# A change to a kernel

A Trainium2 kernel in raw Bass. Each change is traced through the code before it is run; then its result is given, and at the end why.

## The inputs

From the reference program:

~~~python
kernel_name = 'mk_xattn_ffn_d1_seqx_r8_1c531d'
~~~

The reference program's inputs, by name, type and shape:

~~~text
x: float32 [32, 128, 128]
ctx_1024: float32 [32, 128, 128]
L0_ffn_router_w: float32 [16, 128]
L0_ffn_router_bias: float32 [16]
L0_ffn_bank_mag: float32 [16, 128, 256]
L0_ffn_bank_freq: float32 [16, 128, 256]
L0_ffn_bank_phase: float32 [16, 256]
L0_ffn_bank_down: float32 [16, 256, 128]
L0_ffn_norm_w: float32 [128]
~~~

## The kernel

This version passes the check below. Parts that the changes do not touch are left out, as marked.

~~~python
from contextlib import ExitStack
import numpy as np
import concourse.bass as bass
from concourse import mybir
F32 = mybir.dt.float32
BF16 = mybir.dt.bfloat16
I32 = mybir.dt.int32
U32 = mybir.dt.uint32
ALU = mybir.AluOpType
ACT = mybir.ActivationFunctionType
AX = mybir.AxisListType
P = 128
B = 32
HEADS = 16
HEAD = P // HEADS
JH = 4
GRP = 4
NG = B // GRP
E = 16
H = 256
K = 2
TOK = B * P
ROW = 132
REG = TOK + P
NULL_ROW = E * REG
NT = TOK * K // P + E
TG = 8
PAIRS = TG // 2
NTG = NT // TG
ZEROED = 8
DROP = 1 << 20
LN_EPS, RMS_EPS = 1e-5, 1e-6
TWO_PI = 2 * np.pi
MAGIC = 1.5 * 2.0 ** 23
C_CQ, C_SQ, C_CK, C_SK, C_CAUSAL, C_IDENT, C_BEFORE, C_ONES = (P * i for i in range(8))
C_IOTA = 8 * P
C_BASE = C_IOTA + E
C_TILE = C_BASE + E
C_END = C_TILE + NT
# ... lines 40 to 45 left out
    scale = ((2.0 * pair + 0.4 * HEAD) / (1.4 * HEAD)) ** (pos / 512.0)
# ... lines 47 to 61 left out
def output_rows():
    s, b, k = np.meshgrid(np.arange(P), np.arange(B), np.arange(K), indexing="ij")
    return np.ascontiguousarray((k * TOK + b * P + s).reshape(P, B * K).astype(np.int32))
def wait(eng, sem, value):
    if not isinstance(value, int) or value > 0:
        eng.wait_ge(sem, value)
def build(nc, x, ctx_in, router_w, router_bias, bank_mag, bank_freq, bank_phase, bank_down, norm_w,
          consts, rows_of, out):
    xg = nc.dram_tensor("routed_rows", (NULL_ROW + P, ROW), F32).ap()
    yg = nc.dram_tensor("expert_outputs", (K * TOK, P), F32).ap()
# ... lines 72 to 75 left out
    with ExitStack() as st:
        def sb(name, cols, dt=F32, parts=P):
            return st.enter_context(nc.sbuf_tensor(name, [parts, cols], dt))
        def sem(name):
            return st.enter_context(nc.semaphore(name))
        cst = sb("cst", C_END)
# ... lines 82 to 85 left out
        xa = sb("xa", B * P)
        ca = sb("ca", B * P)
        rw = sb("rw", P, parts=E)
        rwT = sb("rwT", E)
        rbias = sb("rbias", E)
        nw = sb("nw", P)
        causal4 = sb("causal4", 4 * P)
        before_b = sb("before_b", P, BF16)
        ones_b = sb("ones_b", P, BF16)
        halfneg = sb("halfneg", 8)
        pad = sb("pad", ROW)
        st1, mv1, ve1, rstd1 = sb("st1", GRP * 6), sb("mv1", GRP * 2), sb("ve1", GRP), sb("rstd1", GRP)
        st2, mv2, ve2, rstd2 = sb("st2", GRP * 6), sb("mv2", GRP * 2), sb("ve2", GRP), sb("rstd2", GRP)
        xn, q1, q2, k1, k2 = (sb(n, P) for n in ("xn", "q1", "q2", "k1", "k2"))
        turned = sb("turned", 10 * 4 * P)
        qexp, kexp, vexp, qT, kT = ([turned[:, (2 * a + i) * 4 * P:(2 * a + i + 1) * 4 * P] for i in range(2)]
                                    for a in range(5))
        masked = sb("masked", 2 * HEADS * P)
        sm = [masked[:, i * HEADS * P:(i + 1) * HEADS * P] for i in range(2)]
        oT = sb("oT", P)
        xln = sb("xln", GRP * P)
        xlnT = sb("xlnT", GRP * P)
        rowb = sb("rowb", GRP * K * ROW)
# ... lines 109 to 135 left out
        ss, sse, rs3 = (sb(n, B) for n in ("ss", "sse", "rs3"))
        ps = st.enter_context(nc.psum_tensor("ps", [P, 8, 512], F32))
        S4 = [ps[:, g, :] for g in range(4)]
        PQ, PK = ps[:, 4, :], ps[:, 5, :]
        P_OT, P_X2 = ps[:, 6, 0:P], ps[:, 6, :]
        P_O, P_LG, P_POS, P_CNT = ps[:, 7, 0:P], ps[:, 7, P:P + GRP * E], ps[:, 7, 256:256 + GRP * E], ps[:, 7, 384:384 + E]
        P_XT, P_HT, P_DOWN = [ps[:, 4, 0:2 * P], ps[:, 7, 0:2 * P]], ps[:, 5, :], ps[:, 6, 0:2 * P]
        identity = cst[:, C_IDENT:C_IDENT + P]
        names = """waited consts_in x_in ctx_in w_in freq_in freq_scaled small_in phase_in tables_ready pow_ready zero_ready rw_turned rw_copied
            ln1_stats ln1_mv ln1_var ln1_rstd ln2_stats ln2_mv ln2_var ln2_rstd
            xn_done q_mul q_exp k_mul k_exp q_turned k_turned q_copied k_copied v_exp
            scores_done masked_done av_done ot_copied o_turned x2_done
            xln_done xln_turned xln_copied logits_done
            lg_done max_done maxi_done ixf_done oh_done sel_done pos_done posb_done prod_done slf_done slot_done
            row_copied row_id msum_done macc_done macc_copied rows_scattered v12_done
            cnt_done tab tab_ready wdiff wexp wk_done fills_done pad_ready
            phase_ready
            idx_copied xt_turned xt_copied mf_done abs_done relu_done tanh_done exp_done ln_done sin_done
            theta_sum turns_done theta_done hid_done h_turned h_copied down_done o_copied
# ... lines 155 to 159 left out
        def wait_apart(eng, *counts):
            for c, v in counts:
                if not isinstance(v, int) or v > 0:
                    eng.wait_ge(c, v)
                    eng.sem_inc(s["waited"], 1)
        def diag(t, outer, dims):
            return bass.AP(tensor=t.tensor, offset=t.offset, ap=[t.ap[0], [P + outer, 4]] + dims)
        def by_head(t):
            return diag(t, HEAD, [[32, 4], [1, HEAD]])
        def by_group_pairs(t):
            return diag(t, 32, [[2, 16], [1, 2]])
        def head_view(a):
            return a.rearrange("p (g j d) -> p j g d", g=4, j=JH)
        def group_pairs(a):
            return a.rearrange("p (g i two) -> p g i two", g=4, two=2)
        def swap(a):
            return a.rearrange("p (i two) -> p i two", two=2)[:, :, ::-1]
        def pairs(a):
            return a.rearrange("p (i two) -> p i two", two=2)
        def batch(t, n, width=P):
            return t[:, bass.ds(n * width, width)]
        def groups_loop(eng, body):
            body(0)
            body(1)
            with eng.Fori(2, NG - 1) as G:
                body(G)
            for G in range(NG - 1, NG + 2):
                body(G)
        def is_in(G, lo, hi):
            return not isinstance(G, int) or lo <= G < hi
        def tiles_loop(eng, body):
            for T in range(4):
                body(T, T % 2)
            with eng.Fori(2, NTG // 2) as u:
                body(u * 2, 0)
                body(u * 2 + 1, 1)
            body(NTG, 0)
            body(NTG + 1, 1)
        def table(eng, t, T, max_val):
            _, values = nc.values_load_multi_w_load_instructions(
                t[0:1, bass.ds(T * TG, TG)], engines=[eng.engine], min_val=0, max_val=max_val,
                skip_runtime_bounds_check_because="the table is made of sums of counts, and capped where it is written")
            return values
        def results_loop(eng, body):
            body(0, 0)
            body(1, 1)
            with eng.Fori(1, NG // 2) as u:
                body(u * 2, 0)
                body(u * 2 + 1, 1)
            body(NG, 0)
            body(NG + 1, 1)
        def t_in(T, lo, hi):
            return not isinstance(T, int) or lo <= T < hi
        block = st.enter_context(nc.Block())
        @block.sync
        def _(sp):
# ... lines 216 to 241 left out
            def tiles(T, par):
                if not t_in(T, 0, NTG):
                    return
                wait_apart(sp, (s["idx_copied"], T - 1), (s["xt_turned"], PAIRS * (T - 1)))
                for i, base in enumerate(table(sp, tb_i, T, NULL_ROW)):
                    sp.dma_start(xt[par][:, i * ROW:(i + 1) * ROW], xg[bass.ds(base, P), :]).then_inc(xt_in[par], 16)
# ... lines 248 to 250 left out
            def load_outputs(g, par):
                if not t_in(g, 0, NG):
                    return
                wait_apart(sp, (o12_in[par], 16 * (g - par)))
                for k, o in enumerate((o1, o2)):
                    sp.dma_start(batch(o, g, GRP * P).rearrange("p (b f) -> p b f", b=GRP),
                                 yg_v[:, k, bass.ds(g * GRP, GRP), :]).then_inc(o12_in[par], 16)
            results_loop(sp, load_outputs)
            with sp.Fori(0, NG) as g:
                wait_apart(sp, (s["out_ready"], g + 1))
                sp.dma_start(out_v[:, bass.ds(g * GRP, GRP), :],
                             batch(o1, g, GRP * P).rearrange("p (b f) -> p b f", b=GRP)).then_inc(s["out_done"], 16)
            sp.wait_ge(s["out_done"], 16 * NG)
        @block.tensor
        def _(pe):
# ... lines 266 to 268 left out
            def turn_qk(m, par):
                pe.wait_ge(s["q_exp"], m + 1)
                wait(pe, s["q_copied"], m)
                for j in range(4):
                    mm = pe.transpose(PQ[:, j * P:(j + 1) * P], qexp[par][:, j * P:(j + 1) * P], identity)
                mm.then_inc(s["q_turned"], 1)
                pe.wait_ge(s["k_exp"], m + 1)
                wait(pe, s["k_copied"], m)
                for g in range(4):
                    mm = pe.transpose(PK[:, g * P:(g + 1) * P], kexp[par][:, g * P:(g + 1) * P], identity)
                mm.then_inc(s["k_turned"], 1)
            def scores(n, par):
                pe.wait_ge(s["q_copied"], n + 1)
                pe.wait_ge(s["k_copied"], n + 1)
                for g in range(4):
                    wait(pe, s["masked_done"], 4 * n + g - 3)
                    pe.matmul(S4[g], kT[par][:, g * P:(g + 1) * P], qT[par][:, :],
                              start=True, stop=True).then_inc(s["scores_done"], 1)
            def values(n, par, turned_groups):
                pe.wait_ge(s["masked_done"], 4 * n + 4)
                pe.wait_ge(s["v_exp"], n + 1)
                wait(pe, s["ot_copied"], n)
                wait(pe, s["xln_copied"], turned_groups)
                for j in range(JH):
                    for g in range(4):
                        mm = pe.matmul(P_OT[32 * g:32 * g + 32, :], vexp[par][:, j * P + 32 * g:j * P + 32 * g + 32],
                                       sm[par][:, (4 * g + j) * P:(4 * g + j + 1) * P],
                                       start=(j == 0), stop=(j == JH - 1))
                mm.then_inc(s["av_done"], 1)
            def turn_o(n, lg_groups, pos_groups):
                pe.wait_ge(s["ot_copied"], n + 1)
                wait(pe, s["x2_done"], n)
                wait(pe, s["lg_done"], lg_groups)
                wait(pe, s["posb_done"], pos_groups)
                pe.transpose(P_O, oT[:, :], identity).then_inc(s["o_turned"], 1)
            def turn_xln(R):
                pe.wait_ge(s["xln_done"], GRP * R + GRP)
                wait(pe, s["ot_copied"], GRP * R + 6 if not isinstance(R, int) else min(GRP * R + 6, B))
                for b in range(GRP):
                    mm = pe.transpose(P_X2[:, b * P:(b + 1) * P], xln[:, b * P:(b + 1) * P], identity)
                mm.then_inc(s["xln_turned"], 1)
            def logits(R):
                pe.wait_ge(s["xln_copied"], R + 1)
                pe.wait_ge(s["x2_done"], GRP * R + 6 if not isinstance(R, int) else min(GRP * R + 6, B))
                for b in range(GRP):
                    mm = pe.matmul(P_LG[:, b * E:(b + 1) * E], xlnT[:, b * P:(b + 1) * P], rwT[:, :], start=True, stop=True)
                mm.then_inc(s["logits_done"], 1)
            def positions(R):
                pe.wait_ge(s["sel_done"], R + 1)
                pe.wait_ge(s["macc_copied"], R + 1)
                pe.wait_ge(s["x2_done"], GRP * R + 8 if not isinstance(R, int) else min(GRP * R + 8, B))
                pe.matmul(P_POS, before_b[:, :], msel[:, :], start=True, stop=False)
                for b in range(GRP - 1):
                    pe.matmul(P_POS[:, (b + 1) * E:].rearrange("p (b e) -> p b e", e=E), ones_b[:, :],
                              msel[:, b * E:(b + 1) * E].unsqueeze(1).to_broadcast([P, GRP - 1 - b, E]), start=False, stop=False)
                pe.matmul(P_POS.rearrange("p (b e) -> p b e", e=E), ones_b[:, :],
                          macc_b[:, :].unsqueeze(1).to_broadcast([P, GRP, E]), start=False, stop=True).then_inc(s["pos_done"], 1)
            pe.wait_ge(s["rw_copied"], 1)
            turn_qk(0, 0)
            def body(G):
                for i in range(GRP):
                    n = GRP * G + i
                    if is_in(G, 0, NG):
                        scores(n, i % 2)
                    if i == 3 and is_in(G, 1, NG + 1):
                        turn_xln(G - 1)
                    if is_in(G, 0, NG) and not (isinstance(G, int) and n + 1 >= B):
                        turn_qk(n + 1, (i + 1) % 2)
                    if not isinstance(G, int) or 0 <= n - 2 < B:
                        turn_o(n - 2, G - 1, G - 1 if i >= 2 else G - 2)
                    if not isinstance(G, int) or 0 <= n - 1 < B:
                        values(n - 1, (i + 1) % 2, G if i == 3 else G - 1)
                    if i == 3 and is_in(G, 1, NG + 1):
                        logits(G - 1)
                    if i == 1 and is_in(G, 2, NG + 2):
                        positions(G - 2)
            groups_loop(pe, body)
            pe.wait_ge(s["macc_copied"], NG + 1)
            pe.matmul(P_CNT, ones_b[:, :], macc_b[:, :], start=True, stop=True).then_inc(s["cnt_done"], 1)
            pe.wait_ge(s["w_in"], 32)
            pe.wait_ge(s["freq_scaled"], 1)
            pe.wait_ge(s["tab_ready"], 1)
            def turn_x(T, par, p):
                m = PAIRS * T + p
                wait(pe, s["xt_copied"], m - 1)
                for i in range(2):
                    t = 2 * p + i
                    mm = pe.transpose(P_XT[p % 2][:, i * P:(i + 1) * P], xt[par][:, t * ROW:t * ROW + P], identity)
                mm.then_inc(s["xt_turned"], 1)
            def turn_h(m, q):
                pe.wait_ge(s["hid_done"], m + 1)
                wait(pe, s["h_copied"], m)
                for c in range(4):
                    mm = pe.transpose(P_HT[:, c * P:(c + 1) * P], hb[q][:, c * P:(c + 1) * P], identity)
                mm.then_inc(s["h_turned"], 1)
            def mag_freq(m, q, experts):
                wait(pe, s["tanh_done"], m - 1)
                wait(pe, s["abs_done"], m - 1)
                wait(pe, s["relu_done"], 2 * (m - 1))
                pe.wait_ge(s["xt_copied"], m + 1)
                for i, e in enumerate(experts):
                    for c in range(2):
                        mm = pe.matmul(ps[:, 2 * q + c, i * H:(i + 1) * H], xtT[q][:, i * P:(i + 1) * P],
                                       wmf[:, bass.ds(e * (2 * H) + c * H, H)], start=True, stop=True)
                mm.then_inc(s["mf_done"], 1)
            def down(m, q, experts):
                pe.wait_ge(s["h_copied"], m + 1)
                wait(pe, s["o_copied"], m)
                for i, e in enumerate(experts):
                    for c in range(2):
                        mm = pe.matmul(P_DOWN[:, i * P:(i + 1) * P], hT[q][:, (2 * i + c) * P:(2 * i + c + 1) * P],
                                       wdn[:, bass.ds(e * (2 * P) + c * P, P)], start=(c == 0), stop=(c == 1))
                mm.then_inc(s["down_done"], 1)
            def tiles(T, par):
                first, last = t_in(T, 0, NTG), t_in(T, 2, NTG + 2)
# ... lines 384 to 403 left out
        def _(act):
            act.wait_ge(s["rw_turned"], 1)
            act.copy(rwT[:, :], P_LG[:, 0:E]).then_inc(s["rw_copied"], 1)
            def take_qk(m, par):
                act.wait_ge(s["q_turned"], m + 1)
                wait(act, s["scores_done"], 4 * (m - 1))
                act.copy(qT[par][:, :], PQ).then_inc(s["q_copied"], 1)
                act.wait_ge(s["k_turned"], m + 1)
                act.copy(kT[par][:, :], PK).then_inc(s["k_copied"], 1)
            def expand_v(m, g, par):
                act.wait_ge(s["ctx_in"], 16 * g + 16)
                wait(act, s["av_done"], m - 1)
                act.copy(by_head(vexp[par]), head_view(batch(ca, m))).then_inc(s["v_exp"], 1)
            act.wait_ge(s["zero_ready"], ZEROED)
            take_qk(0, 0)
            expand_v(0, 0, 0)
            def body(G):
                for i in range(GRP):
                    n = GRP * G + i
                    more = is_in(G, 0, NG) and not (isinstance(G, int) and n + 1 >= B)
                    if more:
                        take_qk(n + 1, (i + 1) % 2)
                    if i == 3 and is_in(G, 1, NG + 1):
                        act.wait_ge(s["xln_turned"], G)
                        wait(act, s["logits_done"], G - 1)
                        act.copy(xlnT[:, :], P_X2).then_inc(s["xln_copied"], 1)
                    if not isinstance(G, int) or 0 <= n - 1 < B:
                        act.wait_ge(s["av_done"], n)
                        wait(act, s["o_turned"], n - 1)
                        act.copy(oT[:, :], P_OT).then_inc(s["ot_copied"], 1)
                    if more:
                        expand_v(n + 1, G + (i + 1) // GRP, (i + 1) % 2)
            groups_loop(act, body)
            act.wait_ge(s["freq_in"], 16)
            freqs = wmf[:, :].rearrange("d (e m h) -> d e m h", e=E, m=2)[:, :, 1, :]
            act.activation(freqs, freqs, ACT.Copy, scale=float(1 / TWO_PI)).then_inc(s["freq_scaled"], 1)
            act.wait_ge(s["phase_in"], 16)
            act.activation(phase[:, :], phase[:, :], ACT.Copy, scale=float(1 / TWO_PI),
                           bias=float((0.1 + np.pi / 2) / TWO_PI)).then_inc(s["phase_ready"], 1)
            act.wait_ge(s["wdiff"], 1)
            act.activation(wtmp[:, :], wtmp[:, :], ACT.Exp).then_inc(s["wexp"], 1)
            def sine(T, par, p):
                m = PAIRS * T + p
                cols = slice(p * 2 * H, (p + 1) * 2 * H)
                act.wait_ge(s["theta_done"], m + 1)
                act.activation(rr[par][:, cols], rr[par][:, cols], ACT.Sin, scale=float(-TWO_PI)).then_inc(s["sin_done"], 1)
            def take_outputs(T, p):
                act.wait_ge(s["down_done"], PAIRS * T + p + 1)
                wait(act, o_scattered[p], 32 * T)
                act.copy(ob[:, 2 * p * P:(2 * p + 2) * P], P_DOWN).then_inc(s["o_copied"], 1)
            def tiles(T, par):
                act.preload_act_table_set("silu_and_others")
                for p in range(PAIRS):
# ... lines 457 to 461 left out
                    if t_in(T, 2, NTG + 2):
                        act.wait_ge(s["h_turned"], PAIRS * (T - 2) + p + 1)
                        wait(act, s["down_done"], PAIRS * (T - 2) + p - 1)
                        act.copy(hT[q][:, :], P_HT).then_inc(s["h_copied"], 1)
                    if t_in(T, 0, NTG):
                        act.wait_ge(s["mf_done"], PAIRS * T + p + 1)
# ... lines 468 to 481 left out
            def results(g, par):
                if t_in(g, 0, NG):
                    act.wait_ge(o12_in[par], 16 * (g - par) + 32)
                    for b in range(GRP):
                        n = g * GRP + b
                        act.activation(batch(o1, n), batch(o1, n), ACT.Copy, scale=wk[:, bass.ds(n, 1)]).then_inc(s["y1_done"], 1)
                if t_in(g, 1, NG + 1):
                    for b in range(GRP):
                        n = (g - 1) * GRP + b
                        act.wait_ge(s["y2_done"], n + 1)
                        act.activation(batch(o2, n), batch(o1, n), ACT.Square,
                                       accum_out=ss[:, bass.ds(n, 1)]).then_inc(s["sq_done"], 1)
            results_loop(act, results)
        @block.vector
        def _(dve):
            for t in qexp:
                dve.memset(t[:, :], 0.0).then_inc(s["zero_ready"], 1)
            dve.memset(rowb[:, :], 0.0).then_inc(s["zero_ready"], 1)
            dve.memset(macc[:, :], 0.0).then_inc(s["macc_done"], 1)
            dve.memset(macc_b[:, :], 0.0).then_inc(s["macc_copied"], 1)
# ... lines 502 to 505 left out
            dve.tensor_copy(causal4[:, :].rearrange("p (j s) -> p j s", j=4),
                            cst[:, C_CAUSAL:C_CAUSAL + P].unsqueeze(1).to_broadcast([P, 4, P])).then_inc(s["tables_ready"], 1)
            dve.tensor_copy(before_b[:, :], cst[:, C_BEFORE:C_BEFORE + P]).then_inc(s["tables_ready"], 1)
            dve.tensor_copy(ones_b[:, :], cst[:, C_ONES:C_ONES + P]).then_inc(s["tables_ready"], 1)
            def stats(xs, stt_, mv, ve, names, count):
                for b in range(GRP):
                    dve.bn_stats(stt_[:, 6 * b:6 * b + 6], xs(b)).then_inc(s[names[0]], 1)
                for b in range(GRP):
                    wait_apart(dve, (s[names[0]], GRP * count + b + 1))
                    dve.bn_aggr(mv[:, 2 * b:2 * b + 2], stt_[:, 6 * b:6 * b + 6]).then_inc(s[names[1]], 1)
                dve.wait_ge(s[names[1]], GRP * count + GRP)
                dve.tensor_scalar(ve[:, :], mv[:, 1:2 * GRP:2], LN_EPS, None, ALU.add).then_inc(s[names[2]], 1)
            def stats1(g):
                dve.wait_ge(s["x_in"], 16 * g + 16)
                stats(lambda b: batch(xa, GRP * g + b), st1, mv1, ve1, ["ln1_stats", "ln1_mv", "ln1_var"], g)
            def rotate_q(m, g, i):
                if i == 0:
                    dve.wait_ge(s["ln1_rstd"], g + 1)
                wait(dve, s["q_mul"], 2 * m)
                dve.tensor_scalar(xn[:, :], batch(xa, m), mv1[:, 2 * i:2 * i + 1], rstd1[:, i:i + 1],
                                  ALU.subtract, ALU.mult).then_inc(s["xn_done"], 1)
                wait(dve, s["q_exp"], m)
                dve.wait_ge(s["xn_done"], m + 1)
                dve.tensor_tensor(q1[:, :], xn[:, :], cst[:, C_CQ:C_CQ + P], ALU.mult).then_inc(s["q_mul"], 1)
                dve.tensor_tensor(pairs(q2[:, :]), swap(xn[:, :]), pairs(cst[:, C_SQ:C_SQ + P]), ALU.mult).then_inc(s["q_mul"], 1)
                dve.wait_ge(s["q_mul"], 2 * m + 2)
                wait(dve, s["q_turned"], m - 1)
                dve.tensor_tensor(by_head(qexp[i % 2]), head_view(q1[:, :]), head_view(q2[:, :]), ALU.add).then_inc(s["q_exp"], 1)
            stats1(0)
            dve.wait_ge(s["zero_ready"], ZEROED)
            for i in range(2):
                rotate_q(i, 0, i)
            def mask(n, par):
                wait(dve, s["av_done"], n - 1)
                for g in range(4):
                    dve.wait_ge(s["scores_done"], 4 * n + g + 1)
                    dve.tensor_tensor(sm[par][:, g * 4 * P:(g + 1) * 4 * P], S4[g], causal4[:, :],
                                      ALU.mult).then_inc(s["masked_done"], 1)
            def add_attention(n):
                dve.wait_ge(s["o_turned"], n + 1)
                dve.tensor_tensor(batch(xa, n), batch(xa, n), P_O, ALU.add).then_inc(s["x2_done"], 1)
            def stats2(R):
                dve.wait_ge(s["x2_done"], GRP * R + GRP)
                stats(lambda b: batch(xa, GRP * R + b), st2, mv2, ve2, ["ln2_stats", "ln2_mv", "ln2_var"], R)
            def normalise(R):
                dve.wait_ge(s["ln2_rstd"], R + 1)
                wait(dve, s["row_copied"], R)
                for b in range(GRP):
                    dve.tensor_scalar(xln[:, b * P:(b + 1) * P], batch(xa, GRP * R + b), mv2[:, 2 * b:2 * b + 1],
                                      rstd2[:, b:b + 1], ALU.subtract, ALU.mult).then_inc(s["xln_done"], 1)
            lg3 = lg[:, :].rearrange("p (b e) -> p b e", b=GRP)
            oh4 = oh[:, :].rearrange("p (b k e) -> p b k e", b=GRP, k=K)
            msel3 = msel[:, :].rearrange("p (b e) -> p b e", b=GRP)
            posb3 = posb[:, :].rearrange("p (b e) -> p b e", b=GRP)
            mx3 = mx8[:, :].rearrange("p (b r) -> p b r", b=GRP)
            mi3 = mi8[:, :].rearrange("p (b r) -> p b r", b=GRP)
            iota = cst[:, C_IOTA:C_IOTA + E].unsqueeze(1).unsqueeze(1)
            base = cst[:, C_BASE:C_BASE + E].unsqueeze(1)
            def take_logits(R):
                dve.wait_ge(s["logits_done"], R + 1)
                dve.tensor_tensor(lg3, P_LG.rearrange("p (b e) -> p b e", b=GRP),
                                  rbias[:, :].unsqueeze(1).to_broadcast([P, GRP, E]), ALU.add).then_inc(s["lg_done"], 1)
            def choose(R):
                wait_apart(dve, (s["lg_done"], R + 1))
# ... lines 570 to 575 left out
                dve.tensor_copy(ixf[:, :].rearrange("p (b k) -> p b k", k=K), mi3[:, :, 0:K]).then_inc(s["ixf_done"], 1)
                dve.tensor_copy(batch(v12, R, GRP * K).rearrange("p (b k) -> p b k", k=K), mx3[:, :, 0:K]).then_inc(s["v12_done"], 1)
                dve.wait_ge(s["ixf_done"], R + 1)
                dve.tensor_tensor(oh4, iota.to_broadcast([P, GRP, K, E]),
# ... lines 580 to 583 left out
            def take_positions(R):
                dve.wait_ge(s["pos_done"], R + 1)
                dve.tensor_tensor(posb3, P_POS.rearrange("p (b e) -> p b e", b=GRP), base.to_broadcast([P, GRP, E]),
                                  ALU.add).then_inc(s["posb_done"], 1)
            def place(R):
                dve.tensor_reduce(msum[:, :], msel3.rearrange("p b e -> p e b"), AX.X, ALU.add).then_inc(s["msum_done"], 1)
                dve.wait_ge(s["posb_done"], R + 1)
                dve.tensor_tensor(prod[:, :].rearrange("p (b k e) -> p b k e", b=GRP, k=K), oh4,
                                  posb3.unsqueeze(2).to_broadcast([P, GRP, K, E]), ALU.mult).then_inc(s["prod_done"], 1)
                dve.wait_ge(s["msum_done"], R + 1)
                dve.wait_ge(s["macc_done"], R + 1)
                dve.tensor_tensor(macc[:, :], macc[:, :], msum[:, :], ALU.add).then_inc(s["macc_done"], 1)
                dve.wait_ge(s["prod_done"], R + 1)
                dve.tensor_reduce(slf[:, :], prod[:, :].rearrange("p (c e) -> p c e", e=E), AX.X, ALU.add).then_inc(s["slf_done"], 1)
                dve.wait_ge(s["macc_done"], R + 2)
                dve.tensor_copy(macc_b[:, :], macc[:, :]).then_inc(s["macc_copied"], 1)
                dve.wait_ge(s["slf_done"], R + 1)
                wait(dve, s["rows_scattered"], 16 * GRP * K * R)
                dve.tensor_copy(sli[:, :], slf[:, :]).then_inc(s["slot_done"], 1)
                rows = rowb[:, :].rearrange("p (b k w) -> p b k w", b=GRP, k=K)
                dve.wait_ge(s["xln_done"], GRP * R + GRP)
                dve.tensor_copy(rows[:, :, :, 0:P], xln[:, :].rearrange("p (b f) -> p b f", b=GRP).unsqueeze(2)
                                .to_broadcast([P, GRP, K, P])).then_inc(s["row_copied"], 1)
                dve.tensor_copy(rowb[:, :].rearrange("p (c w) -> p c w", w=ROW)[:, :, P].bitcast(I32),
                                batch(rowid, R, GRP * K)).then_inc(s["row_id"], 1)
            def body(G):
                for i in range(GRP):
                    n = GRP * G + i
                    if i == 0 and is_in(G, 2, NG + 2):
                        take_logits(G - 2)
                    if i == 2 and is_in(G, 2, NG + 2):
                        take_positions(G - 2)
                    if is_in(G, 0, NG):
                        mask(n, i % 2)
                        if not (isinstance(G, int) and n + 2 >= B):
                            rotate_q(n + 2, G + (i + 2) // GRP, (i + 2) % GRP)
                    if not isinstance(G, int) or 0 <= n - 2 < B:
                        add_attention(n - 2)
                    if i == 0 and is_in(G, 2, NG + 2):
                        choose(G - 2)
                    if i == 1:
                        if is_in(G, 0, NG - 1):
                            stats1(G + 1)
                        if is_in(G, 1, NG + 1):
                            stats2(G - 1)
                    if i == 2 and is_in(G, 2, NG + 2):
                        place(G - 2)
                    if i == 2 and is_in(G, 1, NG + 1):
                        normalise(G - 1)
            groups_loop(dve, body)
            done = [0]
            def step(ins):
                done[0] += 1
                ins.then_inc(s["tab"], 1)
                dve.wait_ge(s["tab"], done[0])
            dve.wait_ge(s["cnt_done"], 1)
            step(dve.tensor_copy(cnt[:, :], P_CNT))
            step(dve.tensor_tensor(fill_f[:, :], cnt[:, :], cst[:, C_BASE:C_BASE + E], ALU.add))
# ... lines 642 to 662 left out
            dve.wait_ge(s["v12_done"], NG)
            dve.tensor_tensor(wtmp[:, :], v3[:, :, 1], v3[:, :, 0], ALU.subtract).then_inc(s["wdiff"], 1)
            dve.wait_ge(s["wexp"], 1)
            step(dve.tensor_scalar(wk[:, B:2 * B], wtmp[:, :], 1.0, None, ALU.add))
            step(dve.reciprocal(wk[:, 0:B], wk[:, B:2 * B]))
            dve.tensor_tensor(wk[:, B:2 * B], wtmp[:, :], wk[:, 0:B], ALU.mult).then_inc(s["wk_done"], 1)
            dve.wait_ge(s["phase_ready"], 1)
            dve.wait_ge(s["tab_ready"], 1)
            def hidden(m, par, p):
                cols = slice(p * 2 * H, (p + 1) * 2 * H)
                dve.wait_ge(s["sin_done"], m + 1)
                wait(dve, s["h_turned"], m - 1)
                dve.tensor_tensor(hb[p % 2][:, :], th[par][:, cols], rr[par][:, cols], ALU.mult).then_inc(s["hid_done"], 1)
            def whole_turns_off(T, par, p):
                cols = slice(p * 2 * H, (p + 1) * 2 * H)
                dve.wait_ge(s["turns_done"], PAIRS * T + p + 1)
                dve.scalar_tensor_tensor(out=rr[par][:, cols], in0=turn[p % 2][:, :], scalar=-float(MAGIC),
                                         in1=rr[par][:, cols], op0=ALU.add,
                                         op1=ALU.subtract).then_inc(s["theta_done"], 1)
            def take_x(m, q):
                dve.wait_ge(s["xt_turned"], m + 1)
                wait(dve, s["mf_done"], m - 1)
                dve.tensor_copy(xtT[q][:, :], P_XT[q]).then_inc(s["xt_copied"], 1)
# ... lines 686 to 723 left out
            def results(g, par):
                if t_in(g, 0, NG):
                    dve.wait_ge(o12_in[par], 16 * (g - par) + 32)
                    for b in range(GRP):
                        n = g * GRP + b
                        dve.wait_ge(s["y1_done"], n + 1)
                        dve.scalar_tensor_tensor(out=batch(o1, n), in0=batch(o2, n), scalar=wk[:, bass.ds(B + n, 1)],
                                                 in1=batch(o1, n), op0=ALU.mult, op1=ALU.add).then_inc(s["y2_done"], 1)
                if t_in(g, 1, NG + 1):
                    dve.wait_ge(s["sq_done"], GRP * g)
                    dve.tensor_scalar(batch(sse, g - 1, GRP), batch(ss, g - 1, GRP),
                                      1.0 / P, RMS_EPS, ALU.mult, ALU.add).then_inc(s["rms_var"], 1)
                if t_in(g, 2, NG + 2):
                    dve.wait_ge(s["rms_done"], g - 1)
                    for b in range(GRP):
                        n = (g - 2) * GRP + b
                        dve.scalar_tensor_tensor(out=batch(o1, n), in0=batch(o1, n), scalar=rs3[:, bass.ds(n, 1)],
                                                 in1=nw[:, :], op0=ALU.mult, op1=ALU.mult).then_inc(s["yn_done"], 1)
                    dve.wait_ge(s["yn_done"], GRP * (g - 1))
                    dve.tensor_tensor(batch(o1, g - 2, GRP * P), batch(o1, g - 2, GRP * P), batch(xa, g - 2, GRP * P),
# ... lines 744 to 746 left out
        def _(pool):
            for t in kexp + vexp:
                pool.memset(t, 0.0).then_inc(s["zero_ready"], 1)
            pool.memset(halfneg[:, :], -0.5).then_inc(s["pow_ready"], 1)
            pool.wait_ge(s["pow_ready"], 1)
            pool.wait_ge(s["consts_in"], 16)
            def root(var_sem, rstd_sem, out_, in_, count):
                pool.wait_ge(var_sem, count + 1)
                pool.tensor_tensor(out_, in_, halfneg[:, 0:GRP], ALU.pow).then_inc(rstd_sem, 1)
            def rotate_k(m, g, par):
                pool.wait_ge(s["ctx_in"], 16 * g + 16)
                wait(pool, s["k_exp"], m)
                pool.tensor_tensor(k1[:, :], batch(ca, m), cst[:, C_CK:C_CK + P], ALU.mult).then_inc(s["k_mul"], 1)
                pool.tensor_tensor(k2[:, :], batch(ca, m), cst[:, C_SK:C_SK + P], ALU.mult).then_inc(s["k_mul"], 1)
                pool.wait_ge(s["k_mul"], 2 * m + 2)
                wait(pool, s["k_turned"], m - 1)
                pool.tensor_tensor(by_group_pairs(kexp[par]), group_pairs(k1[:, :]), group_pairs(k2[:, :])[:, :, :, ::-1],
                                   ALU.add).then_inc(s["k_exp"], 1)
            def scatter(R, first, last):
                if first == 0:
                    wait_apart(pool, (s["slot_done"], R + 1), (s["row_copied"], R + 1), (s["row_id"], R + 1))
                for c in range(first, last):
                    pool.indirect_dma_start(xg, bass.IndirectOffsetOnAxis(ap=sli[:, c:c + 1], axis=0),
                                            rowb[:, c * ROW:(c + 1) * ROW], None,
                                            bounds_check=NULL_ROW - 1, oob_is_err=False).then_inc(s["rows_scattered"], 16)
            pool.wait_ge(s["zero_ready"], ZEROED)
            root(s["ln1_var"], s["ln1_rstd"], rstd1[:, :], ve1[:, :], 0)
            for i in range(2):
                rotate_k(i, 0, i)
            def body(G):
                for i in range(GRP):
                    n = GRP * G + i
                    if is_in(G, 0, NG) and not (isinstance(G, int) and n + 2 >= B):
                        rotate_k(n + 2, G + (i + 2) // GRP, i % 2)
                    if i == 1:
                        if is_in(G, 0, NG - 1):
                            root(s["ln1_var"], s["ln1_rstd"], rstd1[:, :], ve1[:, :], G + 1)
                        if is_in(G, 1, NG + 1):
                            root(s["ln2_var"], s["ln2_rstd"], rstd2[:, :], ve2[:, :], G - 1)
                    if is_in(G, 2, NG + 2):
                        if i == 2:
                            scatter(G - 2, 0, 4)
                        if i == 3:
                            scatter(G - 2, 4, 8)
            groups_loop(pool, body)
            def scatter_outputs(T, par, p):
                wait_apart(pool, (s["o_copied"], PAIRS * T + p + 1))
                for t in (2 * p, 2 * p + 1):
                    pool.indirect_dma_start(yg, bass.IndirectOffsetOnAxis(ap=oid[par][:, t:t + 1], axis=0),
                                            ob[:, t * P:(t + 1) * P], None,
                                            bounds_check=K * TOK - 1, oob_is_err=False).then_inc(o_scattered[p], 16)
            def tiles(T, par):
                for p in range(PAIRS):
                    if t_in(T, 1, NTG + 1):
                        m = PAIRS * (T - 1) + p
                        wait_apart(pool, (s["theta_sum"], m + 1), (s["theta_done"], m - 1))
                        pool.tensor_scalar(turn[p % 2][:, :], rr[1 - par][:, p * 2 * H:(p + 1) * 2 * H], 1.0, float(MAGIC),
                                           ALU.mult, ALU.add).then_inc(s["turns_done"], 1)
                    if p and t_in(T, 2, NTG + 2):
                        scatter_outputs(T - 2, par, p - 1)
                if t_in(T, 2, NTG + 2):
                    scatter_outputs(T - 2, par, PAIRS - 1)
                if t_in(T, 0, NTG):
                    wait_apart(pool, (xt_in[par], 64 * (T - par) + 128), *((o_scattered[p], 32 * (T - 1)) for p in range(PAIRS)))
                    pool.tensor_copy(oid[par][:, :], xt[par][:, :].rearrange("p (t w) -> p t w", w=ROW)[:, :, P].bitcast(I32)
                                     ).then_inc(s["idx_copied"], 1)
            tiles_loop(pool, tiles)
            def results(g, par):
                if t_in(g, 1, NG + 1):
                    root(s["rms_var"], s["rms_done"], batch(rs3, g - 1, GRP), batch(sse, g - 1, GRP), g - 1)
            results_loop(pool, results)
_INS = ["x", "ctx_1024", "L0_ffn_router_w", "L0_ffn_router_bias", "L0_ffn_bank_mag", "L0_ffn_bank_freq",
        "L0_ffn_bank_phase", "L0_ffn_bank_down", "L0_ffn_norm_w"]
def kernel(**inputs):
# ... lines 821 to 828 left out
    for name, a in values:
        arrays[f"in_{name}"] = a
        args.append(nc.dram_tensor(f"in_{name}", a.shape, _mybir.dt.from_np(a.dtype), kind="ExternalInput").ap())
    args.append(nc.dram_tensor("out_0", (B, P, P), _mybir.dt.float32, kind="ExternalOutput").ap())
# ... lines 833 to 836 left out
~~~

## The check

Each version is built for the chip and then run in the instruction-level simulator with its race detector on. The run must end, and the outputs must be finite and agree with the reference within bounds. A version can fail by a data race, a semaphore race, a deadlock, NaN or inf, wrong values, a read of memory that it has not written, or a refusal by the build. The simulator fills memory that was never written with NaN and refuses most reads of bytes that still belong to an earlier tile.

## Change 1, to the kernel above

~~~diff
--- before.py
+++ after.py
@@ -94,9 +94,10 @@
         ones_b = sb("ones_b", P, BF16)
         halfneg = sb("halfneg", 8)
         pad = sb("pad", ROW)
-        st1, mv1, ve1, rstd1 = sb("st1", GRP * 6), sb("mv1", GRP * 2), sb("ve1", GRP), sb("rstd1", GRP)
-        st2, mv2, ve2, rstd2 = sb("st2", GRP * 6), sb("mv2", GRP * 2), sb("ve2", GRP), sb("rstd2", GRP)
-        xn, q1, q2, k1, k2 = (sb(n, P) for n in ("xn", "q1", "q2", "k1", "k2"))
+        st1, mv1, ve1, rstd1, shift1 = sb("st1", GRP * 6), sb("mv1", GRP * 2), sb("ve1", GRP), sb("rstd1", B), sb("shift1", B)
+        st2, mv2, ve2, rstd2, shift2 = sb("st2", GRP * 6), sb("mv2", GRP * 2), sb("ve2", GRP), sb("rstd2", B), sb("shift2", B)
+        xn = [sb(f"xn{i}", P) for i in range(2)]
+        q1, q2, k1, k2 = (sb(n, P) for n in ("q1", "q2", "k1", "k2"))
         turned = sb("turned", 10 * 4 * P)
         qexp, kexp, vexp, qT, kT = ([turned[:, (2 * a + i) * 4 * P:(2 * a + i + 1) * 4 * P] for i in range(2)]
                                     for a in range(5))
@@ -142,7 +143,8 @@
         P_XT, P_HT, P_DOWN = [ps[:, 4, 0:2 * P], ps[:, 7, 0:2 * P]], ps[:, 5, :], ps[:, 6, 0:2 * P]
         identity = cst[:, C_IDENT:C_IDENT + P]
         names = """waited consts_in x_in ctx_in w_in freq_in freq_scaled small_in phase_in tables_ready pow_ready zero_ready rw_turned rw_copied
-            ln1_stats ln1_mv ln1_var ln1_rstd ln2_stats ln2_mv ln2_var ln2_rstd
+            ln1_stats ln1_mv ln1_var ln1_rstd ln1_shift ln2_stats ln2_mv ln2_var ln2_rstd ln2_shift
+            scores_zeroed
             xn_done q_mul q_exp k_mul k_exp q_turned k_turned q_copied k_copied v_exp
             scores_done masked_done av_done ot_copied o_turned x2_done
             xln_done xln_turned xln_copied logits_done
@@ -174,6 +176,8 @@
             return a.rearrange("p (g i two) -> p g i two", g=4, two=2)
         def swap(a):
             return a.rearrange("p (i two) -> p i two", two=2)[:, :, ::-1]
+        def by_query(a):
+            return a.rearrange("p (j s) -> p j s", j=JH)
         def pairs(a):
             return a.rearrange("p (i two) -> p i two", two=2)
         def batch(t, n, width=P):
@@ -282,8 +286,11 @@
                 pe.wait_ge(s["k_copied"], n + 1)
                 for g in range(4):
                     wait(pe, s["masked_done"], 4 * n + g - 3)
-                    pe.matmul(S4[g], kT[par][:, g * P:(g + 1) * P], qT[par][:, :],
-                              start=True, stop=True).then_inc(s["scores_done"], 1)
+                    for c in range(4):
+                        mm = pe.matmul(by_query(S4[g][32 * c:32 * c + 32, :])[:, :, 32 * c:],
+                                       kT[par][:, g * P + 32 * c:g * P + 32 * c + 32], by_query(qT[par])[:, :, 32 * c:],
+                                       start=True, stop=True)
+                    mm.then_inc(s["scores_done"], 1)
             def values(n, par, turned_groups):
                 pe.wait_ge(s["masked_done"], 4 * n + 4)
                 pe.wait_ge(s["v_exp"], n + 1)
@@ -324,6 +331,7 @@
                 pe.matmul(P_POS.rearrange("p (b e) -> p b e", e=E), ones_b[:, :],
                           macc_b[:, :].unsqueeze(1).to_broadcast([P, GRP, E]), start=False, stop=True).then_inc(s["pos_done"], 1)
             pe.wait_ge(s["rw_copied"], 1)
+            pe.wait_ge(s["scores_zeroed"], 4)
             turn_qk(0, 0)
             def body(G):
                 for i in range(GRP):
@@ -414,13 +422,39 @@
                 act.wait_ge(s["ctx_in"], 16 * g + 16)
                 wait(act, s["av_done"], m - 1)
                 act.copy(by_head(vexp[par]), head_view(batch(ca, m))).then_inc(s["v_exp"], 1)
+            def normalise_q(m, g, i):
+                if i == 0:
+                    act.wait_ge(s["ln1_shift"], g + 1)
+                wait(act, s["q_mul"], 2 * (m - 1))
+                act.activation(xn[i % 2][:, :], batch(xa, m), ACT.Identity, scale=rstd1[:, bass.ds(m, 1)],
+                               bias=shift1[:, bass.ds(m, 1)]).then_inc(s["xn_done"], 1)
+            def normalise(R):
+                act.wait_ge(s["ln2_shift"], R + 1)
+                for b in range(GRP):
+                    n = GRP * R + b
+                    act.activation(xln[:, b * P:(b + 1) * P], batch(xa, n), ACT.Identity, scale=rstd2[:, bass.ds(n, 1)],
+                                   bias=shift2[:, bass.ds(n, 1)]).then_inc(s["xln_done"], 1)
+            def copy_rows(R):
+                wait(act, s["rows_scattered"], 16 * GRP * K * R)
+                act.wait_ge(s["xln_done"], GRP * R + GRP)
+                rows = rowb[:, :].rearrange("p (b k w) -> p b k w", b=GRP, k=K)
+                for k in range(K):
+                    act.copy(rows[:, :, k, 0:P], xln[:, :].rearrange("p (b f) -> p b f", b=GRP)).then_inc(s["row_copied"], 1)
             act.wait_ge(s["zero_ready"], ZEROED)
+            for g in range(4):
+                act.copy(S4[g], vexp[1][:, :]).then_inc(s["scores_zeroed"], 1)
+            for i in range(2):
+                normalise_q(i, 0, i)
             take_qk(0, 0)
             expand_v(0, 0, 0)
             def body(G):
                 for i in range(GRP):
                     n = GRP * G + i
                     more = is_in(G, 0, NG) and not (isinstance(G, int) and n + 1 >= B)
+                    if is_in(G, 0, NG) and not (isinstance(G, int) and n + 2 >= B):
+                        normalise_q(n + 2, G + (i + 2) // GRP, (i + 2) % GRP)
+                    if i == 1 and is_in(G, 2, NG + 2):
+                        copy_rows(G - 2)
                     if more:
                         take_qk(n + 1, (i + 1) % 2)
                     if i == 3 and is_in(G, 1, NG + 1):
@@ -433,6 +467,8 @@
                         act.copy(oT[:, :], P_OT).then_inc(s["ot_copied"], 1)
                     if more:
                         expand_v(n + 1, G + (i + 1) // GRP, (i + 1) % 2)
+                    if i == 2 and is_in(G, 1, NG + 1):
+                        normalise(G - 1)
             groups_loop(act, body)
             act.wait_ge(s["freq_in"], 16)
             freqs = wmf[:, :].rearrange("d (e m h) -> d e m h", e=E, m=2)[:, :, 1, :]
@@ -518,23 +554,27 @@
             def stats1(g):
                 dve.wait_ge(s["x_in"], 16 * g + 16)
                 stats(lambda b: batch(xa, GRP * g + b), st1, mv1, ve1, ["ln1_stats", "ln1_mv", "ln1_var"], g)
-            def rotate_q(m, g, i):
-                if i == 0:
-                    dve.wait_ge(s["ln1_rstd"], g + 1)
-                wait(dve, s["q_mul"], 2 * m)
-                dve.tensor_scalar(xn[:, :], batch(xa, m), mv1[:, 2 * i:2 * i + 1], rstd1[:, i:i + 1],
-                                  ALU.subtract, ALU.mult).then_inc(s["xn_done"], 1)
+            def shift(mv, rstd, rstd_sem, shifts, shift_sem, g):
+                dve.wait_ge(rstd_sem, g + 1)
+                dve.scalar_tensor_tensor(out=batch(shifts, g, GRP), in0=mv[:, 0:2 * GRP:2], scalar=-1.0,
+                                         in1=batch(rstd, g, GRP), op0=ALU.mult, op1=ALU.mult).then_inc(shift_sem, 1)
+            def shift_1(g):
+                shift(mv1, rstd1, s["ln1_rstd"], shift1, s["ln1_shift"], g)
+            def shift_2(g):
+                shift(mv2, rstd2, s["ln2_rstd"], shift2, s["ln2_shift"], g)
+            def rotate_q(m, i):
                 wait(dve, s["q_exp"], m)
                 dve.wait_ge(s["xn_done"], m + 1)
-                dve.tensor_tensor(q1[:, :], xn[:, :], cst[:, C_CQ:C_CQ + P], ALU.mult).then_inc(s["q_mul"], 1)
-                dve.tensor_tensor(pairs(q2[:, :]), swap(xn[:, :]), pairs(cst[:, C_SQ:C_SQ + P]), ALU.mult).then_inc(s["q_mul"], 1)
+                dve.tensor_tensor(q1[:, :], xn[i % 2][:, :], cst[:, C_CQ:C_CQ + P], ALU.mult).then_inc(s["q_mul"], 1)
+                dve.tensor_tensor(pairs(q2[:, :]), swap(xn[i % 2][:, :]), pairs(cst[:, C_SQ:C_SQ + P]), ALU.mult).then_inc(s["q_mul"], 1)
                 dve.wait_ge(s["q_mul"], 2 * m + 2)
                 wait(dve, s["q_turned"], m - 1)
                 dve.tensor_tensor(by_head(qexp[i % 2]), head_view(q1[:, :]), head_view(q2[:, :]), ALU.add).then_inc(s["q_exp"], 1)
             stats1(0)
+            shift_1(0)
             dve.wait_ge(s["zero_ready"], ZEROED)
             for i in range(2):
-                rotate_q(i, 0, i)
+                rotate_q(i, i)
             def mask(n, par):
                 wait(dve, s["av_done"], n - 1)
                 for g in range(4):
@@ -547,12 +587,6 @@
             def stats2(R):
                 dve.wait_ge(s["x2_done"], GRP * R + GRP)
                 stats(lambda b: batch(xa, GRP * R + b), st2, mv2, ve2, ["ln2_stats", "ln2_mv", "ln2_var"], R)
-            def normalise(R):
-                dve.wait_ge(s["ln2_rstd"], R + 1)
-                wait(dve, s["row_copied"], R)
-                for b in range(GRP):
-                    dve.tensor_scalar(xln[:, b * P:(b + 1) * P], batch(xa, GRP * R + b), mv2[:, 2 * b:2 * b + 1],
-                                      rstd2[:, b:b + 1], ALU.subtract, ALU.mult).then_inc(s["xln_done"], 1)
             lg3 = lg[:, :].rearrange("p (b e) -> p b e", b=GRP)
             oh4 = oh[:, :].rearrange("p (b k e) -> p b k e", b=GRP, k=K)
             msel3 = msel[:, :].rearrange("p (b e) -> p b e", b=GRP)
@@ -600,10 +634,6 @@
                 dve.wait_ge(s["slf_done"], R + 1)
                 wait(dve, s["rows_scattered"], 16 * GRP * K * R)
                 dve.tensor_copy(sli[:, :], slf[:, :]).then_inc(s["slot_done"], 1)
-                rows = rowb[:, :].rearrange("p (b k w) -> p b k w", b=GRP, k=K)
-                dve.wait_ge(s["xln_done"], GRP * R + GRP)
-                dve.tensor_copy(rows[:, :, :, 0:P], xln[:, :].rearrange("p (b f) -> p b f", b=GRP).unsqueeze(2)
-                                .to_broadcast([P, GRP, K, P])).then_inc(s["row_copied"], 1)
                 dve.tensor_copy(rowb[:, :].rearrange("p (c w) -> p c w", w=ROW)[:, :, P].bitcast(I32),
                                 batch(rowid, R, GRP * K)).then_inc(s["row_id"], 1)
             def body(G):
@@ -613,10 +643,14 @@
                         take_logits(G - 2)
                     if i == 2 and is_in(G, 2, NG + 2):
                         take_positions(G - 2)
+                    if i == 2 and is_in(G, 0, NG - 1):
+                        shift_1(G + 1)
                     if is_in(G, 0, NG):
                         mask(n, i % 2)
+                    if i == 2 and is_in(G, 1, NG + 1):
+                        shift_2(G - 1)
                         if not (isinstance(G, int) and n + 2 >= B):
-                            rotate_q(n + 2, G + (i + 2) // GRP, (i + 2) % GRP)
+                            rotate_q(n + 2, i)
                     if not isinstance(G, int) or 0 <= n - 2 < B:
                         add_attention(n - 2)
                     if i == 0 and is_in(G, 2, NG + 2):
@@ -628,8 +662,6 @@
                             stats2(G - 1)
                     if i == 2 and is_in(G, 2, NG + 2):
                         place(G - 2)
-                    if i == 2 and is_in(G, 1, NG + 1):
-                        normalise(G - 1)
             groups_loop(dve, body)
             done = [0]
             def step(ins):
@@ -764,13 +796,13 @@
                                    ALU.add).then_inc(s["k_exp"], 1)
             def scatter(R, first, last):
                 if first == 0:
-                    wait_apart(pool, (s["slot_done"], R + 1), (s["row_copied"], R + 1), (s["row_id"], R + 1))
+                    wait_apart(pool, (s["slot_done"], R + 1), (s["row_copied"], K * R + K), (s["row_id"], R + 1))
                 for c in range(first, last):
                     pool.indirect_dma_start(xg, bass.IndirectOffsetOnAxis(ap=sli[:, c:c + 1], axis=0),
                                             rowb[:, c * ROW:(c + 1) * ROW], None,
                                             bounds_check=NULL_ROW - 1, oob_is_err=False).then_inc(s["rows_scattered"], 16)
             pool.wait_ge(s["zero_ready"], ZEROED)
-            root(s["ln1_var"], s["ln1_rstd"], rstd1[:, :], ve1[:, :], 0)
+            root(s["ln1_var"], s["ln1_rstd"], batch(rstd1, 0, GRP), ve1[:, :], 0)
             for i in range(2):
                 rotate_k(i, 0, i)
             def body(G):
@@ -780,9 +812,9 @@
                         rotate_k(n + 2, G + (i + 2) // GRP, i % 2)
                     if i == 1:
                         if is_in(G, 0, NG - 1):
-                            root(s["ln1_var"], s["ln1_rstd"], rstd1[:, :], ve1[:, :], G + 1)
+                            root(s["ln1_var"], s["ln1_rstd"], batch(rstd1, G + 1, GRP), ve1[:, :], G + 1)
                         if is_in(G, 1, NG + 1):
-                            root(s["ln2_var"], s["ln2_rstd"], rstd2[:, :], ve2[:, :], G - 1)
+                            root(s["ln2_var"], s["ln2_rstd"], batch(rstd2, G - 1, GRP), ve2[:, :], G - 1)
                     if is_in(G, 2, NG + 2):
                         if i == 2:
                             scatter(G - 2, 0, 4)
~~~

### Trace

1. The diff in order, without judgement.
 - Buffers: `rstd1` and `rstd2` widen from GRP to B columns, `shift1` and `shift2` (B columns) are new, and `xn` becomes two tiles of P columns.
 - Semaphores: `ln1_shift`, `ln2_shift` and `scores_zeroed` are added.
 - `by_query` is added as a view helper.
 - PE `scores`: one matmul per g becomes four matmuls into 32-partition strips of PSUM banks 0 to 3, with queries cut to `32 * c:`.
 - PE prologue: a wait for `scores_zeroed` >= 4.
 - ACT: `normalise_q`, `normalise` and `copy_rows` are added, with zero copies into S4 and calls in the prologue and the body.
 - DVE: `shift` is added, `rotate_q` loses its normalisation, `normalise` and the row copy are removed, and the calls in `body` are rearranged.
 - Pool: the `row_copied` threshold becomes `K * R + K`, and `root` writes into `batch(rstd, g, GRP)`.

2. Buffers and space. Each partition gains 2 x 112 B for `rstd`, 2 x 128 B for the shifts and 512 B for the second `xn`, 992 B in all. The total cannot be formed because allocation lines are left out, and the growth is small.

3. New matmuls in `scores`. Are the operands legal? For c = 3 the output is partitions 96..127 of one bank, shape [32, 4, 32]. The stationary operand is 32 columns of `kT`, and the moving operand is [128, 4, 32]. The Trainium skill's TensorE page makes the output's start partition the column tile, at 0/32/64/96. For c = 0 the free count is 4 x 128 = 512, which fits one bank. The four strips lie in different quadrants, and its PSUM page clears accumulation bits per bank and quadrant, so the four `start=True` do not disturb each other. The increment sits on the last matmul, and matmuls complete in program order.

4. Unwritten columns. Keys 32c..32c+31 skip queries below 32c, which the causal mask multiplies by zero. Who writes those bytes before `mask` reads the whole of `S4[g]`? `act.copy(S4[g], vexp[1][:, :]).then_inc(s["scores_zeroed"], 1)` writes all 512 fp32 columns of each bank. `vexp[1]` was cleared by Pool, and ACT first waits `zero_ready` >= ZEROED. PE waits `scores_zeroed` >= 4 before `turn_qk(0, 0)`. The stale half is therefore finite zero, and it stays zero because no later score writes there. This closes.

5. First normalisation. DVE runs `stats1(0)`, then `shift_1(0)` waits `ln1_rstd` >= 1. Pool's `root` for group 0 gives that after `ln1_var` >= 1, which `stats` increments. `shift` reads `mv1`, and `stats` waited `ln1_mv` >= 4 before it, so the same-engine read-after-write is covered. ACT waits `ln1_shift` >= 1, then writes `xn0` and `xn1` for m = 0 and 1, raising `xn_done` to 2. `scale` and `bias` are [128, 1] pointer operands, which the activation takes. Prologue calls `rotate_q(0, 0)` and `rotate_q(1, 1)` follow on DVE, leaving `q_mul` = 4 and `q_exp` = 2.

6. Reuse of `xn`. Does ACT overwrite `xn0` for m = 2 while DVE reads it for m = 0? `wait(act, s["q_mul"], 2 * (m - 1))` asks for 2 at m = 2, which both reads of m = 0 have given, as q1 and q2 each increment once. At m = 3 it asks for 4. Those two are ordered.

7. Rearranged DVE body. The lines after the change are:
 `if is_in(G, 0, NG):` / `mask(n, i % 2)`
 `if i == 2 and is_in(G, 1, NG + 1):` / `shift_2(G - 1)` / `if not (isinstance(G, int) and n + 2 >= B):` / `rotate_q(n + 2, i)`.
 The guard of `rotate_q` keeps its old indentation, but a new `if` now stands above it. Under which condition does `rotate_q` run? It belongs to `if i == 2 and is_in(G, 1, NG + 1)`. In `body(0)`, `is_in(0, 1, 9)` is false, so no `rotate_q` is called for any i. In later groups it would be called only at i = 2: G = 1 would call `rotate_q(8, 2)`, with m = 3 to 7 never rotated, and m = 2 neither.

8. Consequence, by hand. PE at n = 0 of `body(0)` runs `scores(0)` and then `turn_qk(1)`, which waits `q_exp` >= 2 and passes. At n = 1 it runs `scores(1)`: `q_copied` >= 2 comes from ACT's `take_qk(1)`, so `scores_done` reaches 8. Then `turn_qk(2)` executes `pe.wait_ge(s["q_exp"], m + 1)`, a wait for 3. The value is 2.

9. Can anything raise `q_exp` further? The only incrementing line is the last add in `rotate_q` on DVE. DVE finishes `mask(0)`, `mask(1)` and `stats1(1)`, then at i = 2 runs `shift_1(1)`: Pool's `rotate_k(3)` needs `k_turned` >= 2, given by `turn_qk(1)`, so `ln1_rstd` reaches 2 and this wait passes. `mask(2)` then waits `scores_done` >= 4 * 2 + 1 = 9. PE cannot reach `scores(2)` past its wait. Even were DVE to get through the rest of group 0, it would meet no `rotate_q` there.

10. The other engines. ACT at i = 1 issues `normalise_q(3)` (needs `q_mul` >= 4, met), then `take_qk(2)` waits `q_turned` >= 3, which PE never gives. Pool at i = 2 asks for `k_turned` >= 3 in `rotate_k(4)`; k is turned after the stuck q wait in the same `turn_qk(2)`, so Pool stops too. Every compute engine is waiting.

11. Remaining places, briefly. ACT makes K = 2 `row_copied` increments per group, and Pool asks for `K * R + K`, so the counts agree. `copy_rows` waits `rows_scattered` at 128 R before rewriting `rowb`. In the body, `normalise(G - 1)` is issued after `copy_rows(G - 2)` on ACT, and `turn_xln` waits `xln_done`. These lie beyond the stop.

12. Could another fault be met before it? The parts executed include steps 3 to 6 and two rounds of masks, ordered by waits in the code. `stats1(1)` overwrites `mv1` after DVE's own wait for `q_mul` >= 2 in `rotate_q(0)`, whose increments come from DVE instructions issued after `shift_1(0)` and so cover its read, and ACT reads `shift1` and `rstd1`, whose group columns are separate. No earlier race or refusal appears in the printed lines. The forecast is a hang: PE waits for `q_exp` 3, DVE for `scores_done` 9, on every schedule, because `rotate_q` was swallowed by the `i == 2` branch.

Verdict before the run: it deadlocks (chance of passing: 2 in 100).

### Result

The version deadlocked.

~~~text
DeadlockException: Deadlock detected!
simulate(): machine quiescent with 6 timeline(s) still parked — deadlock:
  Core 0: PE waits for DVE, DVE waits for PE.
  The program has branches, so an instruction said to be still to come may never run.
  Core 0: PE is stuck at I-715 (EventSemaphore, just before kernel.py:277): q_exp (Sem127) is 2 and must be >= 3. DVE I-4959 (TensorTensor, kernel.py:572) would add 1, but comes 61 instructions after I-4859, where DVE is stuck; 1 more instruction would add to it.
  Core 0: DVE is stuck at I-4859 (EventSemaphore, just before kernel.py:582): av_done (Sem137) is 0 and must be >= 1. PE I-743 (Matmult, kernel.py:301) would add 1, but comes 26 instructions after I-715, where PE is stuck; 15 more instructions would add to it.
  Core 0: ACT is stuck at I-3770 (EventSemaphore, just before kernel.py:418): q_turned (Sem130) is 2 and must be >= 3. PE I-719 (Matmult, kernel.py:277) would add 1, but comes 4 instructions after I-715, where PE is stuck; 13 more instructions would add to it.
  Core 0: PL is stuck at I-6839 (TensorTensor, kernel.py:795): k_turned (Sem131) is 2 and must be >= 3. PE I-725 (Matmult, kernel.py:282) would add 1, but comes 9 instructions after I-715, where PE is stuck; 13 more instructions would add to it.
  Core 0: SP is stuck at I-96 (RegisterMove, just before kernel.py:203): tab (Sem164) is 0 and must be >= 3. DVE I-5532 (TensorCopy, kernel.py:672) would add 1, but comes 336 instructions after I-4859, where DVE is stuck; 19 more instructions would add to it.
~~~

## Trying a fix

Step 7 found it: `rotate_q` fell under the `shift_2` guard. PE's `q_exp` 2 against 3 is step 8's wait; DVE parks in `mask(2)` at `av_done` 0 against 1, ahead of any `scores_done` wait. The repair gives `rotate_q` its own guard.

~~~diff
--- before.py
+++ after.py
@@ -650,6 +650,6 @@
                     if i == 2 and is_in(G, 1, NG + 1):
                         shift_2(G - 1)
-                        if not (isinstance(G, int) and n + 2 >= B):
-                            rotate_q(n + 2, i)
+                    if is_in(G, 0, NG) and not (isinstance(G, int) and n + 2 >= B):
+                        rotate_q(n + 2, i)
                     if not isinstance(G, int) or 0 <= n - 2 < B:
                         add_attention(n - 2)
~~~

With its own guard, `rotate_q` covers m = 2 to 31, matching ACT's `normalise_q` calls, and raises `q_exp` to 3 before `turn_qk(2)` needs it. At i = 2, `shift_1(G + 1)` precedes the rotation that depends on it, and `shift_2(G - 1)` precedes ACT's `normalise(G - 1)`. No buffer grows. The remaining risk lies in code first reached now: ACT and DVE writing disjoint columns of `rowb`, and rounding of the new affine form near router ties. Both look small. Chance of passing: 90 in 100.

The patched version failed with a data race.

~~~text
RaceCondition: Single-core race (core 0)
WRITE(xln) without proper synchronization with prior op READ(xln) which is Activation instruction #214, but this WRITE is only synchronized with Activation instructions through #212.
Prior Instruction I-4160 : ACT TensorCopy out=[dt.float32@rowb_set+132:[[1056, 128], [264, 4], [1, 128]]] in=[dt.float32@xln_set:[[512, 128], [1, 512]]]  update:S[row_copied]++1
Current Instruction I-4162 : ACT Activation wait:S[ln2_shift]>=8 out=[dt.float32@xln_set:[[512, 128], [1, 128]]] in=[dt.float32@xa_set+3584:[[4096, 128], [1, 128]], dt.float32@shift2_set+28:[[32, 128], [1, 1]], dt.float32@rstd2_set+28:[[32, 128], [1, 1]], 0] func=ActivationFunctionType.Identity  update:S[xln_done]++1
~~~

### A second try, on top of the first

The first fault is gone; another that it hid now shows. ACT's I-4160, the second copy of `copy_rows(6)`, reads `xln`; I-4162 in `normalise(7)` writes it (`xa_set+3584` is batch 28, `ln2_shift` >= 8). ACT is known finished only through #212, while the read is #214. Change 1 moved `normalise` off DVE and dropped `wait(dve, s["row_copied"], R)`. In this last group `ln2_shift` does not prove ACT's row copies complete, and `xln_turned` covers PE's reads of `xln`, not these copies. Until G = 7, later `take_qk` waits bring ACT's progress back through PE; at G = 8 no `take_qk` remains. The repair waits for the previous group's copies. Each group now adds K = 2 to `row_copied`, so R earlier groups make `K * R`, here 14, where the old count R would be too low.

~~~diff
--- before.py
+++ after.py
@@ -431,4 +431,5 @@
             def normalise(R):
                 act.wait_ge(s["ln2_shift"], R + 1)
+                wait(act, s["row_copied"], K * R)
                 for b in range(GRP):
                     n = GRP * R + b
~~~

`copy_rows(R - 1)` is issued at i = 1, before `normalise(R)` at i = 2 on the same engine, so the count `K * R` is always reached and no cycle is added. For R = 0 the helper skips the wait. On DVE, `lg_done` and `x2_done` waits still cover the reuse of `slf` and `mv2` in the tail. What remains is a buffer reused in left-out lines, or values shifted by the affine rounding. Chance of passing: 86 in 100.

The patched version passed the check.

The run confirms both patches together. The first restores one rotation per batch, with its own guard. The second makes `normalise` wait until the copies of the previous group have read `xln`. They cure both faults, and nothing of the change is given up. Neither the risk seen in left-out lines nor the one at router ties showed. No run tested the `row_copied` line without the guard, and the patched version was not run on a chip.

## Why change 1 failed

The rule for the deadlock comes from the code: each wait needs an increment that is issued without depending on it. Before the change `rotate_q` stood under `if is_in(G, 0, NG):`, once for each batch.

The second rule is the check's: a compute instruction that overwrites a buffer needs a wait or an explicit drain that covers its earlier compute readers, also when those readers run on its own engine. Before the change `xln` was written and copied by DVE, and `wait(dve, s["row_copied"], R)` stood in front of the writes. The move to ACT dropped that wait. In the groups before the last one, waits meant for other data happened to cover the copies. The last group, where q is no longer turned, has none. Both the copy and the overwrite stand in ACT's in-order queue, and no run shows whether a chip would spoil `xln` there without the wait.

The semaphore counts are part of the program, so a chip would hang on the missing rotations as well (not run); the Trainium skill's hang guide lists an unsatisfiable set of semaphore waits as a cause.

The trace in hindsight. The first cause was right; steps 7 and 8 decided it. Step 9 is false on DVE's stop: "`mask(2)` then waits `scores_done` >= 4 * 2 + 1 = 9"; the first wait in `mask(2)` is on `av_done`. Step 12 repeats it: "DVE for `scores_done` 9". Step 4's "stale half" is three eighths: 0, 32, 64 and 96 of 128 queries are skipped in the four strips. The ACT and Pool waits of step 10 agree with the message. Step 4 rested on left-out causal constants; the patched version keeps those matmuls and agrees with the reference.

Step 11 noted `normalise` after `copy_rows` on ACT and looked at the waits on `rows_scattered` and `xln_done`, but did not test the overwrite of `xln`. The run of the first try failed there.

To carry over. When a call is inserted above an indented guard in a loop body, re-read which `if` now owns the guarded call, then count its semaphore's increments over the first group against the first wait that needs more than the prologue gave. When work moves to another engine, carry over each wait that protected its buffers, with the count rescaled, unless another wait covers the same readers in every group; test that in the last groups too, where other waits may have run out.
